# A change to a kernel

A Trainium2 kernel in raw Bass. Each change is traced through the code before it is run; then its result is given, and at the end why.

## The inputs

From the reference program:

~~~python
kernel_name = 'mk_xattn_ffn_d2_seqx_r4_82f186'
~~~

The reference program's inputs, by name, type and shape:

~~~text
x: float32 [4, 1024, 256]
ctx_1024: float32 [4, 77, 256]
mask_BxS2_ik0: int32 [4, 77]
L0_xattn_W_Q: float32 [256, 256]
L0_xattn_b_Q: float32 [256]
L0_xattn_W_K: float32 [256, 256]
L0_xattn_b_K: float32 [256]
L0_xattn_W_V: float32 [256, 256]
L0_xattn_b_V: float32 [256]
L0_xattn_W_O: float32 [256, 256]
L0_xattn_b_O: float32 [256]
L0_ffn_q_node_w: float32 [15, 256]
L0_ffn_q_node_b: float32 [15]
L0_ffn_q_w1: float32 [16, 256, 64]
L0_ffn_q_b1: float32 [16, 64]
L0_ffn_q_w2: float32 [16, 64, 256]
L0_ffn_q_b2: float32 [16, 256]
L0_ffn_k_node_w: float32 [15, 256]
L0_ffn_k_node_b: float32 [15]
L0_ffn_k_w1: float32 [16, 256, 64]
L0_ffn_k_b1: float32 [16, 64]
L0_ffn_k_w2: float32 [16, 64, 256]
L0_ffn_k_b2: float32 [16, 256]
L0_ffn_v_node_w: float32 [15, 256]
L0_ffn_v_node_b: float32 [15]
L0_ffn_v_w1: float32 [16, 256, 64]
L0_ffn_v_b1: float32 [16, 64]
L0_ffn_v_w2: float32 [16, 64, 256]
L0_ffn_v_b2: float32 [16, 256]
L1_xattn_q_w: float32 [256, 256]
L1_xattn_q_b: float32 [256]
L1_xattn_k_w: float32 [256, 256]
L1_xattn_k_b: float32 [256]
L1_xattn_v_w: float32 [256, 256]
L1_xattn_v_b: float32 [256]
L1_ffn_router_w: float32 [256, 8]
L1_ffn_router_b: float32 [8]
L1_ffn_w_c_fc: float32 [8, 256, 1024]
L1_ffn_b_c_fc: float32 [8, 1, 1024]
L1_ffn_w_gate: float32 [8, 256, 1024]
L1_ffn_b_gate: float32 [8, 1, 1024]
L1_ffn_w_c_proj: float32 [8, 1024, 256]
L1_ffn_b_c_proj: float32 [8, 1, 256]
~~~

## The kernel

This version passes the check below. Parts that the changes do not touch are left out, as marked.

~~~python
import concourse.bass as bass
from concourse import mybir
from contextlib import ExitStack
F32 = mybir.dt.float32
BF16 = mybir.dt.bfloat16
I32 = mybir.dt.int32
U32 = mybir.dt.uint32
ALU = mybir.AluOpType
ACT = mybir.ActivationFunctionType
AX = mybir.AxisListType
P = 128
B, SEQ, D = 4, 1024, 256
NT = B * SEQ // P
TPB = SEQ // P
GT = 4
DC = D // P
# ... lines 17 to 59 left out
def xattn_ffn_kernel(nc, x_in, ctx_in, mask_in, xa, ffn, moe, out):
    es = ExitStack()
    with es:
# ... lines 63 to 69 left out
        ident = sb("ident", [P, P])
# ... lines 71 to 81 left out
        wq = {L: sb(f"wq_{L}", [P, DC, D]) for L in "ac"}
        bq = {L: sb(f"bq_{L}", [P, DC]) for L in "ac"}
        bk = {L: sb(f"bk_{L}", [P, DC]) for L in "ac"}
        wo = sb("wo", [P, DC, D])
# ... lines 86 to 92 left out
        before = sb("before", [P, NT + 1, LEAVES3], BF16)
# ... lines 94 to 122 left out
        sorted_in, sorted_out = ([nc.dram_tensor(f"sorted_{d}{s}", [SET_ROWS, D], F32, kind="Internal").ap()
                                  for s in range(3)] for d in ("in", "out"))
        slots_in = nc.dram_tensor("slots_in", [SLOT_ROWS, D], F32, kind="Internal").ap()
        slots_out = nc.dram_tensor("slots_out", [EXPERTS * SLOTS, D], F32, kind="Internal").ap()
        with ExitStack() as r1:
# ... lines 128 to 137 left out
            sa = {
                "y": sb("y", [P, 2, D], scope=r1),
                "yT": sb("yT", [P, DC, GT * P], scope=r1),
                "qT": sb("qT", [P, 2, DC, GT * P], scope=r1),
# ... lines 142 to 146 left out
                "oT": sb("oT", [P, DC, P], scope=r1),
# ... lines 148 to 187 left out
        psO = pb("psO", [P, 512])
        psM = pb("psM", [P, 512])
# ... lines 190 to 199 left out
        N_ = {}
        for L in "ac":
            for n in ("yT_done", "yT_copied", "q_done", "q_copied", "scores_done", "shifted", "exp_done",
                      "prT_done", "prT_copied", "pv_done", "o_ready", "oT_done", "oT_copied", "wo_done",
                      "y_ready", "x_biased", "x_updated", "chain"):
                N_[L, n] = sem(f"{L}_{n}")
        for L in "bd":
# ... lines 207 to 210 left out
        for n in ("tr_done", "tr_copied", "scores_done", "bias_ready", "exp_done", "pT_done", "pT_copied", "pv_done",
                  "x_updated", "chain"):
# ... lines 213 to 228 left out
        def prep_sync(sp):
            sp.dma_start(ctx_sb[:], ctx_in.rearrange("b s d -> s b d")).then_inc(s_ctx, 16)
            for L in "ac":
                sp.dma_start(wk[L][:], xa[L]["wk"].rearrange("(c p) n -> p c n", p=P)).then_inc(s_w, 16)
                sp.dma_start(wv[L][:], xa[L]["wv"].rearrange("(c p) n -> p c n", p=P)).then_inc(s_w, 16)
                sp.dma_start(wq[L][:], xa[L]["wq"].rearrange("(c p) n -> p c n", p=P)).then_inc(s_w, 16)
            sp.dma_start(wo[:], xa["a"]["wo"].rearrange("(c p) n -> p c n", p=P)).then_inc(s_w, 16)
        def prep_loads_act(act):
            act.dma_start(x[:, 0:TPB, :], x_v[:, 0:TPB, :]).then_inc(s_x0, 16)
            for L in "ac":
                act.dma_start(bq[L][:], xa[L]["bq"]).then_inc(s_w, 16)
# ... lines 240 to 245 left out
        def prep_pool(pool):
            ch = Link(pool, s_poolc)
            ch(nc.gpsimd.memset(ident[:], 0.0))
            nc.gpsimd.affine_select(out=ident[:], in_=ident[:], compare_op=ALU.not_equal, fill=1.0, base=0,
                                    pattern=[[-1, P]], channel_multiplier=1).then_inc(s_ident, 1)
            ch(nc.gpsimd.memset(headsel[:], 1.0 / DK ** 0.5))
            ch(nc.gpsimd.affine_select(out=headsel[:], in_=headsel[:], compare_op=ALU.is_ge, fill=0.0, base=0,
                                       pattern=[[-DK, HH]], channel_multiplier=1))
            nc.gpsimd.affine_select(out=headsel[:], in_=headsel[:], compare_op=ALU.is_ge, fill=0.0, base=DK - 1,
                                    pattern=[[DK, HH]], channel_multiplier=-1).then_inc(s_hs, 1)
            nc.gpsimd.memset(mean128[:], 1.0 / P).then_inc(s_const, 1)
            for L in "ac":
                nc.gpsimd.memset(vb[L][:, :, :, DK:VW], 1.0).then_inc(s_const, 1)
            consts_pool(pool, ch)
            pool.wait_ge(s_hs, 1)
            key_blocks(pool, nc.gpsimd, "c", 2 * DC)
        def key_blocks(eng, e, L, copied):
            eng.wait_ge(p_kc, copied)
            for b in range(B):
                for j in range(DC):
                    e.tensor_tensor(
                        out=kb[L][:, b, j],
                        in0=kT[L][:, j, b * CTX:(b + 1) * CTX].unsqueeze(1).broadcast_to([P, HH, CTX]),
                        in1=headsel[:].unsqueeze(2).broadcast_to([P, HH, CTX]),
                        op=ALU.mult).then_inc(s_kb[L], 1)
        def prep_pe(pe):
            pe.wait_ge(s_ident, 1)
            pe.wait_ge(s_ctx, 16)
            for b in range(B):
                for c in range(DC):
                    i = nc.tensor.transpose(psS[:, c, 0, b * CTX:(b + 1) * CTX], ctx_sb[:, b, c * P:(c + 1) * P],
                                            ident[0:CTX, 0:CTX])
                    if b == B - 1:
                        i.then_inc(p_ctxT, 1)
            pe.wait_ge(s_w, 16 * N_W)
            pe.wait_ge(p_ctxTc, DC)
            for n, (L, j) in enumerate((L, j) for L in "ac" for j in range(DC)):
                for c in range(DC):
                    i = nc.tensor.matmul(psS[:, n // 2, n % 2, 0:B * CTX], wk[L][:, c, j * P:(j + 1) * P],
                                         ctxT[:, c, :], start=(c == 0), stop=(c == DC - 1))
                i.then_inc(p_k, 1)
            for n, (L, b) in enumerate((L, b) for L in "ac" for b in range(B)):
                if n >= 2:
                    pe.wait_ge(p_vc, n - 1)
                for c in range(DC):
                    i = nc.tensor.matmul(psT[0:CTX, n % 2, 0:D], ctxT[:, c, b * CTX:(b + 1) * CTX],
                                         wv[L][:, c, :], start=(c == 0), stop=(c == DC - 1))
                i.then_inc(p_v, 1)
        def prep_act(act):
            for c in range(DC):
                act.wait_ge(p_ctxT, c + 1)
                nc.scalar.copy(ctxT[:, c, :], psS[:, c, 0, 0:B * CTX]).then_inc(p_ctxTc, 1)
            act.wait_ge(s_w, 16 * N_W)
            for n, (L, j) in enumerate((L, j) for L in "ac" for j in range(DC)):
                act.wait_ge(p_k, n + 1)
                nc.scalar.activation(kT[L][:, j, :], psS[:, n // 2, n % 2, 0:B * CTX], ACT.Identity,
                                     bias=bk[L][:, j:j + 1]).then_inc(p_kc, 1)
        def prep_dve(dve):
            dve.wait_ge(s_mask, 16)
            nc.vector.tensor_scalar(neg[:].rearrange("p b s -> p (b s)"), mask_sb[:], 0, NEG,
                                    ALU.is_gt, ALU.mult).then_inc(s_neg, 1)
            dve.wait_ge(s_w, 16 * N_W)
            for n, (L, b) in enumerate((L, b) for L in "ac" for b in range(B)):
                dve.wait_ge(p_v, n + 1)
                nc.vector.tensor_tensor(
                    out=vb[L][:, b, :, 0:DK],
                    in0=psT[0:CTX, n % 2, 0:D].rearrange("p (h d) -> p h d", h=HEADS),
                    in1=bv_bc[L][:].rearrange("p (h d) -> p h d", h=HEADS), op=ALU.add).then_inc(p_vc, 1)
            dve.wait_ge(s_hs, 1)
            key_blocks(dve, nc.vector, "a", DC)
        def bodies(eng, step, chain=None, per=0):
            for k in range(STEPS):
                step(0, k, True, False)
            done = chain.base + chain.n if chain else 0
            with eng.Fori(1, B - 1) as b:
                if chain:
                    chain.restart(b * per + (done - per))
                for k in range(STEPS):
                    step(b, k, False, False)
                assert not chain or chain.n == per
            if chain:
# ... lines 327 to 375 stand in the diff
                        o = psS[:, k % 2, q, 0:HQ * CTX].rearrange("p (h s) -> p h s", h=HQ)
                        j = k % 2
                        lhs = sa["qT"][:, g, j, ((k // 2) % GT) * P:((k // 2) % GT + 1) * P]
                        m = nc.tensor.matmul(o, lhs, kb[L][:, b, j, q * HQ:(q + 1) * HQ, :],
                                             start=True, stop=(L == "a"))
                        if L == "c":
# ... lines 382 to 425 stand in the diff
                        if not (first and k < 2):
                            pe.wait_ge(N_[L, "prT_copied"], 2 * (n - 2) + q + 1)
                        for h in range(HQ):
                            m = nc.tensor.transpose(psT[0:CTX, q, h * P:(h + 1) * P],
                                                    sa["pr"][:, (k - 1) % 2, q * HQ + h, :], ident[:])
                        m.then_inc(N_[L, "prT_done"], 1)
                if k - 2 < STEPS and not (first and k < 2):
                    pe.wait_ge(N_[L, "prT_copied"], 2 * (n - 2) + 2)
                    if not (first and k < 3):
                        pe.wait_ge(N_[L, "o_ready"], n - 2)
                    bb = b if k >= 2 else b - 1
                    for h in range(HH):
# ... lines 438 to 461 stand in the diff
                n = STEPS * b + k
                if k - 1 < STEPS and not (first and k < 1):
# ... lines 464 to 479 stand in the diff
                    for q in range(2):
                        act.wait_ge(N_[L, "prT_done"], 2 * (n - 1) + q + 1)
# ... lines 482 to 493 stand in the diff
        def batch_rstd(ch):
            ch.wait()
            m_even, q_even, m_odd, q_odd = (stat[:, :, i] for i in (1, 2, 4, 5))
            v, t, r = nw[:, 0], nw[:, 1], rstd[:]
            ch.count(nc.vector.tensor_tensor(out=mean[:], in0=m_even, in1=m_odd, op=ALU.add))
            ch.count(nc.vector.tensor_tensor(out=t, in0=m_even, in1=m_odd, op=ALU.subtract))
            ch(nc.vector.tensor_tensor(out=v, in0=q_even, in1=q_odd, op=ALU.add))
            ch.count(nc.vector.tensor_scalar(mean[:], mean[:], 0.5, None, ALU.mult))
            ch(nc.vector.tensor_tensor(out=t, in0=t, in1=t, op=ALU.mult))
            ch(nc.vector.scalar_tensor_tensor(v, t, D / 4.0, v, ALU.mult, ALU.add))
            ch(nc.vector.tensor_scalar(v, v, 1.0 / D, EPS, ALU.mult, ALU.add))
            ch(nc.vector.tensor_scalar(r.bitcast(I32), v.bitcast(I32), -0.5, float(0x5F3759DF), ALU.mult, ALU.add))
            for _ in range(3):
                ch(nc.vector.tensor_tensor(out=t, in0=r, in1=r, op=ALU.mult))
                ch(nc.vector.scalar_tensor_tensor(t, t, -0.5, v, ALU.mult, ALU.mult))
                ch(nc.vector.scalar_tensor_tensor(r, t, 1.5, r, ALU.add, ALU.mult))
        LN_CHAIN = TPB + 8 + 9
        def normalise(dst, T, i):
            return nc.vector.tensor_scalar(dst, x[:, T, :], mean[:, i:i + 1], rstd[:, i:i + 1], ALU.subtract, ALU.mult)
        def xattn_dve(dve, L):
            ch = Link(dve, N_[L, "chain"])
            def norm_tile(b, g, i):
                T = GT * (2 * b + g) + i
                if not (isinstance(b, int) and b == 0 and g == 0 and i < 2):
                    dve.wait_ge(N_[L, "yT_done"], T - 1)
                normalise(sa["y"][:, i % 2, :], T, GT * (g % 2) + i).then_inc(N_[L, "y_ready"], 1)
            def step(b, k, first, last):
                n = STEPS * b + k
                if 3 <= k + (0 if first else 3) and k - 3 < STEPS:
                    par, tp, j = (k - 3) % 2, ((k - 3) // 2) % 2, (k - 3) % 2
                    dve.wait_ge(N_[L, "pv_done"], n - 2)
                    pv = psO[:, 0:HH * VW].rearrange("p (h d) -> p h d", h=HH)
                    ch(nc.vector.reciprocal(sa["rinv"][:, par, :], pv[:, :, DK]))
                    if j == 0 and not (first and k < 7):
                        dve.wait_ge(N_[L, "oT_done" if L == "a" else "x_updated"], TPB * b + (k - 3) // 2 - 1)
                    nc.vector.tensor_tensor(
                        out=sa["o"][:, tp, j * P:(j + 1) * P].rearrange("p (h d) -> p h d", h=HH),
                        in0=pv[:, :, 0:DK], in1=sa["rinv"][:, par, :].unsqueeze(2).broadcast_to([P, HH, DK]),
                        op=ALU.mult).then_inc(N_[L, "o_ready"], 1)
                if k < STEPS:
                    dve.wait_ge(N_[L, "scores_done"], n + 1)
                    s = psS[:, k % 2, :, 0:HQ * CTX].rearrange("p q (h s) -> p q h s", h=HQ)
                    mx = sa["mx"][:, k % 2, :].rearrange("p (q h) -> p q h", q=2)
                    ch(nc.vector.tensor_reduce(mx, s, AX.X, ALU.max))
                    if not (first and k < 2):
                        dve.wait_ge(N_[L, "prT_done"], 2 * (n - 2) + 2)
                    nc.vector.tensor_tensor(
                        out=sa["pr"][:, k % 2].rearrange("p (q h) s -> p q h s", q=2), in0=s,
                        in1=mx.unsqueeze(3).broadcast_to([P, 2, HQ, CTX]), op=ALU.subtract)\
                        .then_inc(N_[L, "shifted"], 1)
                if L == "a" and k % 2 == 1 and not (first and k < 7):
# ... lines 545 to 551 stand in the diff
                        dve.wait_ge(s_x, 16)
# ... lines 553 to 560 stand in the diff
                dve.wait_ge(N_["g", "x_updated"], NT)
            for T in range(TPB):
                tile_stats(ch, T, T)
# ... lines 564 to 569 stand in the diff
                with pool.Fori(0, NT) as T:
                    pool.wait_ge(N_["a", "y_ready"], T + 1)
                    nc.gpsimd.tensor_tensor(out=x[:, T, :], in0=x[:, T, :], in1=bo_bc[:], op=ALU.add)\
                        .then_inc(N_["a", "x_biased"], 1)
            else:
                with pool.Fori(0, NT // 2) as t2:
                    for u in range(2):
                        pool.wait_ge(N_["c", "o_ready"], 4 * t2 + 2 * u + 2)
                        nc.gpsimd.tensor_tensor(out=x[:, 2 * t2 + u, :], in0=x[:, 2 * t2 + u, :],
                                                in1=sa["o"][:, u, :], op=ALU.add).then_inc(N_["c", "x_updated"], 1)
        def route_sync(sp):
            sp.dma_start(nodew[:], ffn["node_w"].rearrange("(c p) n -> p c n", p=P)).then_inc(s_node, 16)
            sp.dma_start(nodeb[:], ffn["node_b"].partition_broadcast(P)).then_inc(s_node, 16)
            sp.dma_start(routerw[:], moe["router_w"].rearrange("(c p) n -> p c n", p=P)).then_inc(s_node, 16)
            sp.dma_start(routerb[:], moe["router_b"].partition_broadcast(P)).then_inc(s_node, 16)
            sp.wait_ge(s_zeros, 1)
            rows = zq[:, 0:ZR, :]
            n = P * ZR
            for buf in (*sorted_in, slots_in[0:SLOT_FILL, :]):
                for i in range(buf.shape[0] // n):
                    sp.dma_start(buf[i * n:(i + 1) * n, :].rearrange("(p r) d -> p r d", p=P), rows)\
                        .then_inc(s_zfill, 16)
        N_ZFILL = 16 * (3 * SET_ROWS + SLOT_FILL) // (P * ZR)
        def consts_pool(pool, ch):
            nc.gpsimd.memset(zq[:, 0:ZR, :], 0.0).then_inc(s_zeros, 1)
            ch(nc.gpsimd.memset(tri[:], 1.0))
            ch(nc.gpsimd.affine_select(out=tri[:], in_=tri[:], compare_op=ALU.is_ge, fill=0.0, base=0,
                                       pattern=[[1, P]], channel_multiplier=-1))
            ch(nc.gpsimd.memset(ones_bf[:], 1.0))
            ch(nc.gpsimd.memset(before[:, 0, :], 0.0))
            ch(nc.gpsimd.memset(ones_row[:], 1.0))
            for s in range(3):
                ch(nc.gpsimd.memset(set_leaf0[:, s, :], float(s % 2 * LEAVES)))
            ch(nc.gpsimd.iota(tile_row[:], pattern=[[P, SET_TILES]], base=0, channel_multiplier=0,
                              allow_small_or_imprecise_dtypes=True))
            ch(nc.gpsimd.iota(batch0[:], pattern=[[CAP, B]], base=0, channel_multiplier=0,
                              allow_small_or_imprecise_dtypes=True))
            ch(nc.gpsimd.iota(expert_id[:], pattern=[[1, EXPERTS]], base=0, channel_multiplier=0,
                              allow_small_or_imprecise_dtypes=True))
            nc.gpsimd.iota(trash[:], pattern=[[P * B, TOPK * TPB], [P, B]], base=ROW_TRASH, channel_multiplier=1,
                           allow_small_or_imprecise_dtypes=True).then_inc(s_tables, 1)
        def transposed_z(pe, L, T, k):
            for c in range(DC):
                m = nc.tensor.transpose(psT[:, k % 2, c * P:(c + 1) * P], zq[:, T, c * P:(c + 1) * P], ident[:])
            m.then_inc(N_[L, "zT_done"], 1)
        def route_pe(pe, L, w, width, wait_w):
            wait_w(pe)
            def scores(b, k, first):
                T = TPB * b + k
                pe.wait_ge(N_[L, "zT_copied"], T + 1)
                if k == 0 and not first:
                    pe.wait_ge(N_[L, "scores_used"], b)
                for c in range(DC):
                    m = nc.tensor.matmul(psO[:, k * width:(k + 1) * width], zT_of[L][:, k % 2, c, :], w[:, c, :],
                                         start=(c == 0), stop=(c == DC - 1))
                m.then_inc(N_[L, "node_done"], 1)
            def body(b, first):
                for k in range(TPB):
                    T = TPB * b + k
                    pe.wait_ge(N_[L, "z_ready"], T + 1)
                    if not (first and k < 2):
                        pe.wait_ge(N_[L, "zT_copied"], T - 1)
                    transposed_z(pe, L, T, k)
                    if k:
                        scores(b, k - 1, first)
                scores(b, TPB - 1, first)
            for b in range(B):
                body(b, b == 0)
        def route_act(act, L):
            def body(b, first):
                for k in range(TPB):
                    T = TPB * b + k
                    act.wait_ge(N_[L, "zT_done"], T + 1)
                    if not (first and k < 2):
                        act.wait_ge(N_[L, "node_done"], T - 1)
                    nc.scalar.copy(zT_of[L][:, k % 2], psT[:, k % 2, 0:D].rearrange("p (c t) -> p c t", c=DC))\
                        .then_inc(N_[L, "zT_copied"], 1)
            body(0, True)
            with act.Fori(1, B) as b:
                body(b, False)
# ... lines 650 to 656 left out
        def tree_dve(dve):
# ... lines 658 to 660 left out
            dve.wait_ge(N_["a", "x_updated"], NT)
            dve.wait_ge(s_tables, 1)
            ch(nc.vector.tensor_scalar(nodeb[:], nodeb[:], -1.0, None, ALU.mult))
            def body(b, first):
                route_norm(dve, ch, "b", b)
                dve.wait_ge(N_["b", "node_done"], TPB * (b + 1))
                ch(nc.vector.tensor_tensor(
                    out=bits[:].rearrange("p (t n) -> p t n", t=TPB),
                    in0=psO[:, 0:TPB * NODES3].rearrange("p (t n) -> p t n", t=TPB),
# ... lines 670 to 672 left out
                ch.count(nc.vector.tensor_scalar(p1[:, :, 0], bv[:, :, 0], -1.0, 1.0, ALU.mult, ALU.add))
# ... lines 674 to 685 left out
                for k in range(TPB):
                    T = TPB * b + k
                    i = nc.vector.tensor_tensor(out=before[:, T + 1, :], in0=before[:, T, :], in1=onehot[:, T, :], op=ALU.add)
# ... lines 689 to 700 left out
            ch(nc.vector.tensor_scalar(cnt_i[:], psO[:, 0:LEAVES3], float(P - 1), None, ALU.add))
            ch(nc.vector.tensor_scalar(cnt_i[:], cnt_i[:], 7, 7, ALU.arith_shift_right, ALU.logical_shift_left))
            ch(nc.vector.tensor_copy(padded[:], cnt_i[:]))
            for s in range(3):
                r = slice(s * LEAVES, (s + 1) * LEAVES)
                ch(nc.vector.tensor_tensor_scan(incl[:, r], ones_row[:, 0:LEAVES], padded[:, r], 0.0, ALU.mult, ALU.add))
            ch(nc.vector.tensor_tensor(out=base[:], in0=incl[:], in1=padded[:], op=ALU.subtract))
            ch(nc.vector.tensor_scalar(base[:], base[:], -1.0, None, ALU.add))
            for b in range(B):
                dve.wait_ge(N_["b", "rank_done"], 2 + b)
                r = psS[:, b // 2, b % 2, 0:TPB * LEAVES3].rearrange("p (t m) -> p t m", t=TPB)
                ch(nc.vector.tensor_tensor(out=rowt[:], in0=r, in1=base[:].unsqueeze(1).broadcast_to([P, TPB, LEAVES3]),
                                           op=ALU.add))
                ch(nc.vector.tensor_tensor(out=rowt[:], in0=rowt[:], in1=onehot[:, b * TPB:(b + 1) * TPB, :], op=ALU.mult))
                ch(nc.vector.tensor_reduce(rowf[:], rowt[:].rearrange("p t (s l) -> p s t l", s=3), AX.X, ALU.add))
# ... lines 716 to 719 left out
            ch(nc.vector.tensor_reduce(leaff[:], ends[:], AX.X, ALU.add))
            ch(nc.vector.tensor_scalar(leaff[:], leaff[:], float(LEAVES - 1), None, ALU.min))
            nc.vector.tensor_tensor(out=leaf_i[:].rearrange("p (s t) -> p s t", s=3), in0=leaff[:],
                                    in1=set_leaf0[:], op=ALU.add).then_inc(s_leaf, 1)
        def rank_pe(pe):
            pe.wait_ge(N_["b", "scores_used"], B)
            nc.tensor.matmul(psO[:, 0:LEAVES3], ones_bf[:], before[:, NT, :], start=True, stop=True)\
# ... lines 727 to 787 left out
        def ffn_sync(sp):
# ... lines 789 to 795 left out
            sp.wait_ge(N_["a", "x_updated"], NT)
# ... lines 797 to 826 left out
        def ffn_pe(pe):
            def step(it, u, first, last):
                i = it * FS + u
                if u < FS:
# ... lines 831 to 834 left out
                    for c in range(DC):
                        m = nc.tensor.transpose(psT[:, u % 2, c * P:(c + 1) * P], zt[:, u, c * P:(c + 1) * P], ident[:])
# ... lines 837 to 854 left out
        def ffn_act(act):
            def step(it, u, first, last):
                i = it * FS + u
                if u < FS:
# ... lines 859 to 861 left out
                    nc.scalar.copy(zT[:, u % 2], psT[:, u % 2, 0:D].rearrange("p (c t) -> p c t", c=DC))\
# ... lines 863 to 866 left out
                    nc.scalar.copy(w1s[:, u % WS, :], w1_of[:, bass.ds(r, 1), :].rearrange("p o n -> p (o n)"))
                    nc.scalar.copy(w2s[:, u % WS, :], w2_of[:, bass.ds(r, 1), :].rearrange("p o n -> p (o n)"))\
# ... lines 869 to 873 left out
        def ffn_dve(dve):
            def step(it, u, first, last):
                i = it * FS + u
                if u - 1 < FS and not (first and u < 1):
# ... lines 878 to 881 left out
                    nc.vector.tensor_scalar(hT[0:LEAF_W, (u - 1) % 2, :], psS[0:LEAF_W, 0, (u - 1) % 2, 0:P],
                                            w1s[0:LEAF_W, v, DC * LEAF_W:DC * LEAF_W + 1], 0.0, ALU.add, ALU.max)\
# ... lines 884 to 907 left out
        def sa_pe(pe):
            def transpose_tile(src, count_free):
                if count_free is not None:
                    pe.wait_ge(N_["g", "tr_copied"], count_free)
                for c in range(DC):
                    m = nc.tensor.transpose(psM[:, c * P:(c + 1) * P], src[:, c * P:(c + 1) * P], ident[:])
                m.then_inc(N_["g", "tr_done"], 1)
            def step(b, k, first, last):
                n = TPB * b + k
                if k < TPB:
# ... lines 918 to 926 left out
                    if k == 0 and not last:
                        pe.wait_ge(s_kgath, 16 * TPB * (b + 2))
                    transpose_tile(kg[:, k, :], 2 * n + TPB + 1)
                    if not (last and k == TPB - 1):
# ... lines 931 to 933 left out
                if k - 1 < TPB and not (first and k < 1):
                    pe.wait_ge(N_["g", "exp_done"], n)
                    for h in range(2):
                        if not (first and k < 2):
                            pe.wait_ge(N_["g", "pT_copied"], 2 * (n - 2) + h + 1)
                        for q in range(4):
                            m = nc.tensor.transpose(psT[:, h, q * P:(q + 1) * P],
                                                    pg[:, (k - 1) % 2, (4 * h + q) * P:(4 * h + q + 1) * P], ident[:])
                        m.then_inc(N_["g", "pT_done"], 1)
                if k - 2 < TPB and not (first and k < 2):
                    pe.wait_ge(N_["g", "pT_copied"], 2 * (n - 2) + 2)
                    if not (first and k < 3):
                        pe.wait_ge(N_["g", "x_updated"], n - 2)
# ... lines 947 to 949 left out
                    for q in range(8):
                        m = nc.tensor.matmul(psO[:, 0:D], pgT[:, k % 2, q, :], vg[:, bb % 2, q, :],
# ... lines 952 to 959 left out
        def sa_act(act):
            def copy_key(b, k, n):
                act.wait_ge(N_["g", "tr_done"], n)
                nc.scalar.copy(kTs[:, b % 2, :, k * P:(k + 1) * P],
                               psM[:, 0:D].rearrange("p (c t) -> p c t", c=DC)).then_inc(N_["g", "tr_copied"], 1)
            def copy_query(par, n):
                act.wait_ge(N_["g", "tr_done"], n)
                nc.scalar.copy(qTs[:, par], psM[:, 0:D].rearrange("p (c t) -> p c t", c=DC))\
                    .then_inc(N_["g", "tr_copied"], 1)
            def step(b, k, first, last):
                n = TPB * b + k
                if k - 1 < TPB and not (first and k < 1):
# ... lines 972 to 974 left out
                    nc.scalar.activation(pg[:, (k - 1) % 2, :], psS[:, (k - 1) % 2].rearrange("p h s -> p (h s)"),
                                         ACT.Exp, bias=nmax[:, (k - 1) % 2:(k - 1) % 2 + 1], scale=SA_SCALE,
                                         accum_out=psum_exp[:, (k - 1) % 4:(k - 1) % 4 + 1])\
                        .then_inc(N_["g", "exp_done"], 1)
                if k < TPB:
                    copy_key(b + 1, k, 2 * n + TPB + 2)
                    if not (last and k == TPB - 1):
                        copy_query((k + 1) % 2, 2 * n + TPB + 3)
                if k - 1 < TPB and not (first and k < 1):
                    if not (first and k < 3):
                        act.wait_ge(N_["g", "pv_done"], n - 2)
                    for h in range(2):
                        act.wait_ge(N_["g", "pT_done"], 2 * (n - 1) + h + 1)
                        nc.scalar.copy(pgT[:, (k - 1) % 2, 4 * h:4 * h + 4, :],
# ... lines 989 to 993 left out
        def sa_dve(dve):
            ch = Link(dve, N_["g", "chain"])
            def step(b, k, first, last):
# ... lines 997 to 1006 left out
                if k - 2 < TPB and not (first and k < 2):
# ... lines 1008 to 1010 left out
                    nc.vector.scalar_tensor_tensor(x[:, T, :], psO[:, 0:D], rsum[:, k % 2:k % 2 + 1], x[:, T, :],
                                                   ALU.mult, ALU.add).then_inc(N_["g", "x_updated"], 1)
# ... lines 1013 to 1021 left out
        def topk_dve(dve):
            ch = Link(dve, N_["d", "chain"])
            dve.wait_ge(N_["c", "x_updated"], NT)
            dve.wait_ge(s_node, 16 * 4)
            def body(b):
                route_norm(dve, ch, "d", b)
                dve.wait_ge(N_["d", "node_done"], TPB * (b + 1))
                nc.vector.tensor_tensor(
                    out=logit[:, bass.ds(b * TPB, TPB), :],
                    in0=psO[:, 0:TPB * EXPERTS].rearrange("p (t e) -> p t e", t=TPB),
                    in1=routerb[:].unsqueeze(1).broadcast_to([P, TPB, EXPERTS]), op=ALU.add)\
# ... lines 1033 to 1054 left out
            for q in range(TOPK * TPB - 1):
                i = nc.vector.tensor_tensor(out=ohb[:, q + 1], in0=ohb[:, q], in1=ohs[:, q], op=ALU.add)
# ... lines 1057 to 1061 left out
            ch(nc.vector.tensor_scalar(prob[:, 0, :], prob[:, 1, :], 1.0, None, ALU.add))
            ch(nc.vector.reciprocal(prob[:, 0, :], prob[:, 0, :]))
            ch(nc.vector.tensor_tensor(out=prob[:, 1, :], in0=prob[:, 1, :], in1=prob[:, 0, :], op=ALU.mult))
            for k in range(TOPK):
                ch.count(nc.vector.tensor_scalar(xrow[:, k * TPB:(k + 1) * TPB],
                                                 choice[:, :, k].rearrange("p (b t) -> p t b", b=B),
                                                 float(SLOTS), -1.0, ALU.mult, ALU.add))
            ch.wait()
            ch(nc.vector.tensor_tensor(out=xrow[:], in0=xrow[:], in1=batch0[:].unsqueeze(1).broadcast_to([P, TOPK * TPB, B]),
                                       op=ALU.add))
# ... lines 1072 to 1074 left out
            ch(nc.vector.tensor_reduce(rankf[:], rankt[:], AX.X, ALU.add))
            ch(nc.vector.scalar_tensor_tensor(xrow[:], rankf[:], float(CAP), xrow[:], ALU.min, ALU.add))
# ... lines 1077 to 1080 left out
            nc.vector.tensor_tensor(out=write_i[:], in0=xrow[:], in1=trash[:], op=ALU.add).then_inc(s_rows, 1)
# ... lines 1082 to 1100 left out
        def moe_sync(sp):
# ... lines 1102 to 1113 left out
            sp.wait_ge(N_["c", "x_updated"], NT)
# ... lines 1115 to 1124 left out
        def moe_pe(pe):
            NB = len(BLOCKS)
            def transposes(t, q, blk, first):
                if blk == 0:
                    pe.wait_ge(s_xload[q], 32 * (t + 1))
                for i in range(blk * 4, min(blk * 4 + 4, ROWT)):
# ... lines 1131 to 1134 left out
                    for c in range(DC):
                        m = nc.tensor.transpose(psT[:, i % 2, c * P:c * P + r], xr[0:r, q, i, c * P:(c + 1) * P], ident[0:r, 0:r])
                    m.then_inc(N_["e", "xT_done"], 1)
            def outputs(t, q, blk, first):
                for i in range(blk * 4, min(blk * 4 + 4, ROWT)):
# ... lines 1140 to 1146 left out
                    po = (psO, psM)[i % 2]
# ... lines 1148 to 1151 left out
            def body(t, first, last):
                for q in range(2):
                    for blk, (c0, w) in enumerate(BLOCKS):
# ... lines 1155 to 1159 left out
                        for m_ in range(HCH):
# ... lines 1161 to 1171 left out
                            if m_ == 4:
# ... lines 1173 to 1175 left out
                                elif not last:
                                    transposes(t + 1, 0, 0, False)
                if last:
# ... lines 1179 to 1182 left out
        def moe_act(act):
            NB = len(BLOCKS)
            def copies(t, q, blk):
                for i in range(blk * 4, min(blk * 4 + 4, ROWT)):
# ... lines 1187 to 1189 left out
                    nc.scalar.copy(xT[:, (q * NB + blk) % 2, :, (i % 4) * P:(i % 4) * P + r],
# ... lines 1191 to 1195 left out
            def body(t, first, last):
                for q in range(2):
                    for blk, (c0, w) in enumerate(BLOCKS):
                        pos = q * NB + blk
                        for m_ in range(HCH):
# ... lines 1201 to 1204 left out
                            nc.scalar.activation(hb[:, m_ % 2, 0:w], psS[:, m_ % 2, 0, 0:w], ACT.Identity,
                                                 bias=bcg[:, q, m_:m_ + 1]).then_inc(N_["e", "h_ready"], 1)
# ... lines 1207 to 1215 left out
                            if m_ == 4:
# ... lines 1217 to 1219 left out
                                elif not last:
                                    copies(t + 1, 0, 0)
                if last:
# ... lines 1223 to 1225 left out
        def moe_dve(dve):
            NB = len(BLOCKS)
            def outputs(t, q, blk, first):
                for i in range(blk * 4, min(blk * 4 + 4, ROWT)):
# ... lines 1230 to 1235 left out
                    nc.vector.tensor_tensor(out=yo[0:r, i % YS, :], in0=(psO, psM)[i % 2][0:r, 0:D], in1=bp[0:r, q, :],
                                            op=ALU.add).then_inc(N_["e", "o_copied"], 1)
            def body(t, first, last):
                for q in range(2):
                    for blk, (c0, w) in enumerate(BLOCKS):
                        pos = q * NB + blk
                        for m_ in range(HCH):
# ... lines 1243 to 1247 left out
                            nc.vector.scalar_tensor_tensor(hg[:, m_ % 2, 0:w], psS[:, m_ % 2, 1, 0:w],
                                                           bcg[:, q, HCH + m_:HCH + m_ + 1], hb[:, m_ % 2, 0:w],
                                                           ALU.add, ALU.mult).then_inc(N_["e", "gated"], 1)
# ... lines 1251 to 1253 left out
                if last:
                    outputs(t, 1, NB - 1, False)
            turns(dve, body)
            with dve.Fori(0, NT // GS) as g:
                for u in range(GS):
                    T = g * GS + u
                    dve.wait_ge(s_yload[u], 32 * (g + 1))
                    ch_fin = nc.vector.scalar_tensor_tensor(x[:, T, :], yg[:, u, 0, :], prob[:, 0, bass.ds(T, 1)], x[:, T, :],
                                                            ALU.mult, ALU.add)
                    ch_fin.then_inc(s_half, 1)
                    dve.wait_ge(s_half, T + 1)
                    nc.vector.scalar_tensor_tensor(x[:, T, :], yg[:, u, 1, :], prob[:, 1, bass.ds(T, 1)], x[:, T, :],
                                                   ALU.mult, ALU.add).then_inc(s_fin, 1)
# ... lines 1267 to 1340 left out
def kernel(**inputs):
# ... lines 1342 to 1346 left out
    def dram(name, a=None):
        a = np.ascontiguousarray(inputs[name] if a is None else a)
        arrays[f"in_{name}"] = a
        return nc.dram_tensor(f"in_{name}", a.shape, mybir.dt.from_np(a.dtype), kind="ExternalInput").ap()
    def weight(k, name, transposed=False):
# ... lines 1352 to 1354 left out
        if k in ("bq", "bk"):
            a = a.reshape(DC, P).T
        return dram(name, a)
    xa = {
        "a": {k: weight(k, f"L0_xattn_{n}") for k, n in (("wq", "W_Q"), ("bq", "b_Q"), ("wk", "W_K"), ("bk", "b_K"),
                                                    ("wv", "W_V"), ("bv", "b_V"), ("wo", "W_O"), ("bo", "b_O"))},
        "c": {k: weight(k, f"L1_xattn_{n}", transposed=True)
              for k, n in (("wq", "q_w"), ("bq", "q_b"), ("wk", "k_w"), ("bk", "k_b"), ("wv", "v_w"), ("bv", "v_b"))},
# ... lines 1363 to 1384 left out
    out = nc.dram_tensor("out", x_in.shape, F32, kind="ExternalOutput").ap()
# ... lines 1386 to 1388 left out
~~~

## The check

Each version is built for the chip and then run in the instruction-level simulator with its race detector on. The run must end, and the outputs must be finite and agree with the reference within bounds. A version can fail by a data race, a semaphore race, a deadlock, NaN or inf, wrong values, a read of memory that it has not written, or a refusal by the build. The simulator fills memory that was never written with NaN and refuses most reads of bytes that still belong to an earlier tile.

## Change 1, to the kernel above

~~~diff
--- before.py
+++ after.py
@@ -327,49 +327,48 @@
                 chain.restart(done + (B - 2) * per)
             for k in range(STEPS + DRAIN):
                 step(B - 1, k, False, True)
-        def front_use(k):
-            return {1: [(1, "y", 0)], 3: [(0, "y", 1), (1, "y", 2)], 5: [(0, "y", 3), (1, "q", 0)],
-                    7: [(0, "q", 1)]}.get(k % 8, [])
-        def front_pe(pe, L, b, g, kind, i):
-            G = 2 * b + g
-            if kind == "y":
-                T = GT * G + i
+        def query_piece(f):
+            return f % 2, (f - GT) // 2
+        def front_pe(pe, L, G, f, first=False):
+            if f < GT:
+                T = GT * G + f
                 pe.wait_ge(N_[L, "y_ready"], T + 1)
+                if f:
+                    pe.wait_ge(N_[L, "yT_copied"], T)
+                elif not first:
+                    pe.wait_ge(N_[L, "q_copied"], GT * G)
                 for c in range(DC):
-                    m = nc.tensor.transpose(psM[:, c * P:(c + 1) * P], sa["y"][:, i % 2, c * P:(c + 1) * P], ident[:])
+                    m = nc.tensor.transpose(psM[:, c * P:(c + 1) * P], sa["y"][:, f % 2, c * P:(c + 1) * P], ident[:])
                 m.then_inc(N_[L, "yT_done"], 1)
             else:
-                pe.wait_ge(N_[L, "yT_copied"], GT * G + GT)
+                j, h = query_piece(f)
+                if f == GT:
+                    pe.wait_ge(N_[L, "yT_copied"], GT * G + GT)
+                else:
+                    pe.wait_ge(N_[L, "q_copied"], GT * G + (f - GT))
                 for c in range(DC):
-                    m = nc.tensor.matmul(psM[:], wq[L][:, c, i * P:(i + 1) * P], sa["yT"][:, c, :],
+                    m = nc.tensor.matmul(psM[:, 0:2 * P], wq[L][:, c, j * P:(j + 1) * P],
+                                         sa["yT"][:, c, h * 2 * P:(h + 1) * 2 * P],
                                          start=(c == 0), stop=(c == DC - 1))
                 m.then_inc(N_[L, "q_done"], 1)
-        def front_act(act, L, b, g, kind, i):
-            G = 2 * b + g
-            if kind == "y":
-                T = GT * G + i
-                act.wait_ge(N_[L, "yT_done"], T + 1)
-                nc.scalar.copy(sa["yT"][:, :, i * P:(i + 1) * P],
+        def front_act(act, L, G, g2, f):
+            if f < GT:
+                act.wait_ge(N_[L, "yT_done"], GT * G + f + 1)
+                nc.scalar.copy(sa["yT"][:, :, f * P:(f + 1) * P],
                                psM[:, 0:D].rearrange("p (c t) -> p c t", c=DC)).then_inc(N_[L, "yT_copied"], 1)
             else:
-                act.wait_ge(N_[L, "q_done"], 2 * G + i + 1)
-                nc.scalar.activation(sa["qT"][:, g % 2, i, :], psM[:], ACT.Identity,
-                                     bias=bq[L][:, i:i + 1]).then_inc(N_[L, "q_copied"], 1)
+                j, h = query_piece(f)
+                act.wait_ge(N_[L, "q_done"], GT * G + (f - GT) + 1)
+                nc.scalar.activation(sa["qT"][:, g2, j, h * 2 * P:(h + 1) * 2 * P], psM[:, 0:2 * P], ACT.Identity,
+                                     bias=bq[L][:, j:j + 1]).then_inc(N_[L, "q_copied"], 1)
         def xattn_pe(pe, L):
-            def m_free(front_y, front_q, outs):
-                if front_y is not None:
-                    pe.wait_ge(N_[L, "yT_copied"], front_y)
-                if front_q is not None:
-                    pe.wait_ge(N_[L, "q_copied"], front_q)
-                if outs is not None:
-                    pe.wait_ge(N_[L, "x_updated"], outs)
             def step(b, k, first, last):
                 n = STEPS * b + k
                 drain = k >= STEPS
                 if not drain:
                     g = k // 8
-                    if k % 8 == 0:
-                        pe.wait_ge(N_[L, "q_copied"], 2 * (2 * b + g) + 2)
+                    if k % 4 == 0:
+                        pe.wait_ge(N_[L, "q_copied"], GT * (2 * b + g) + (2 if k % 8 == 0 else 4))
                     if not (first and k < 2):
                         pe.wait_ge(N_[L, "shifted"], n - 1)
                     for q in range(2):
@@ -382,44 +381,18 @@
                             m = nc.tensor.matmul(o, mean128[:], neg[:, b, :].unsqueeze(1).broadcast_to([P, HQ, CTX]),
                                                  start=False, stop=True)
                     m.then_inc(N_[L, "scores_done"], 1)
-                fronts = [] if (last and k >= 8) else front_use(k)
-                def slot(s):
-                    for sl, kind, i in fronts:
-                        if sl == s:
-                            G = 2 * b + k // 8 + 1
-                            if kind == "y" and i > 0:
-                                m_free(GT * G + i, None, None)
-                            if kind == "q" and i == 1:
-                                m_free(None, 2 * G + 1, None)
-                            if L == "a" and not (first and k < 7):
-                                m_free(None, None, TPB * b + (k - 1 - 6) // 2 + 1)
-                            front_pe(pe, L, b, k // 8 + 1, kind, i)
-                    if L == "a" and k % 2 == 0 and not (first and k < 6) :
-                        T = TPB * b + (k - 6) // 2
-                        if s == 0:
-                            if not (last and k >= 10):
-                                G = 2 * b + (k - 1) // 8 + 1
-                                kk = (k - 1) % 8
-                                if kk == 7:
-                                    m_free(None, 2 * G + 2, None)
-                                elif kk == 5:
-                                    m_free(None, 2 * G + 1, None)
-                                else:
-                                    m_free(GT * G + (1 if kk == 1 else 3), None, None)
-                            if not (first and k < 8):
-                                m_free(None, None, T)
-                            pe.wait_ge(N_[L, "o_ready"], 2 * T + 2)
-                            for c in range(DC):
-                                m = nc.tensor.transpose(psM[:, c * P:(c + 1) * P],
-                                                        sa["o"][:, ((k - 6) // 2) % 2, c * P:(c + 1) * P], ident[:])
-                            m.then_inc(N_[L, "oT_done"], 1)
-                        else:
-                            pe.wait_ge(N_[L, "oT_copied"], T + 1)
-                            for c in range(DC):
-                                m = nc.tensor.matmul(psM[:, 0:D], sa["oT"][:, c, :], wo[:, c, :],
-                                                     start=(c == 0), stop=(c == DC - 1))
-                            m.then_inc(N_[L, "wo_done"], 1)
-                slot(0)
+                if not (last and k >= 8):
+                    front_pe(pe, L, 2 * b + k // 8 + 1, k % 8)
+                out_tile = L == "a" and k % 2 == 0 and not (first and k < 6)
+                T = TPB * b + (k - 6) // 2
+                if out_tile:
+                    pe.wait_ge(N_[L, "o_ready"], 2 * T + 2)
+                    if not (first and k < 8):
+                        pe.wait_ge(N_[L, "oT_copied"], T)
+                    for c in range(DC):
+                        m = nc.tensor.transpose(psM[:, D + c * P:D + (c + 1) * P],
+                                                sa["o"][:, ((k - 6) // 2) % 2, c * P:(c + 1) * P], ident[:])
+                    m.then_inc(N_[L, "oT_done"], 1)
                 if k - 1 < STEPS and not (first and k < 1):
                     pe.wait_ge(N_[L, "exp_done"], n)
                     for q in range(2):
@@ -438,24 +411,24 @@
                         m = nc.tensor.matmul(psO[:, h * VW:(h + 1) * VW], sa["prT"][:, k % 2, h, :],
                                              vb[L][:, bb, (k % 2) * HH + h, :], start=True, stop=True)
                     m.then_inc(N_[L, "pv_done"], 1)
-                slot(1)
+                if out_tile:
+                    pe.wait_ge(N_[L, "oT_copied"], T + 1)
+                    if not (first and k < 8):
+                        pe.wait_ge(N_[L, "x_updated"], T)
+                    for c in range(DC):
+                        m = nc.tensor.matmul(psO[:, D:2 * D], sa["oT"][:, c, :], wo[:, c, :],
+                                             start=(c == 0), stop=(c == DC - 1))
+                    m.then_inc(N_[L, "wo_done"], 1)
             if L == "a":
                 pe.wait_ge(s_ident, 1)
             else:
                 pe.wait_ge(N_["g", "tr_copied"], TPB + 2 * NT)
-            for i in range(GT):
-                if i:
-                    m_free(i, None, None)
-                front_pe(pe, L, 0, 0, "y", i)
-            for i in range(DC):
-                if i:
-                    m_free(None, 1, None)
-                front_pe(pe, L, 0, 0, "q", i)
+            for f in range(8):
+                front_pe(pe, L, 0, f, f == 0)
             pe.wait_ge(s_kb[L], B * DC)
             pe.wait_ge(p_vc, 2 * B)
             pe.wait_ge(s_const, 3)
             pe.wait_ge(s_neg, 1)
-            pe.wait_ge(N_[L, "q_copied"], DC)
             bodies(pe, step)
         def xattn_act(act, L):
             def step(b, k, first, last):
@@ -464,16 +437,12 @@
                     act.wait_ge(N_[L, "shifted"], n)
                     pr = sa["pr"][:, (k - 1) % 2].rearrange("p h s -> p (h s)")
                     nc.scalar.activation(pr, pr, ACT.Exp).then_inc(N_[L, "exp_done"], 1)
-                def slot(s):
-                    for sl, kind, i in ([] if (last and k >= 8) else front_use(k)):
-                        if sl == s:
-                            front_act(act, L, b, k // 8 + 1, kind, i)
-                    if s == 0 and L == "a" and k % 2 == 0 and not (first and k < 6):
-                        T = TPB * b + (k - 6) // 2
-                        act.wait_ge(N_[L, "oT_done"], T + 1)
-                        nc.scalar.copy(sa["oT"][:], psM[:, 0:D].rearrange("p (c t) -> p c t", c=DC))\
-                            .then_inc(N_[L, "oT_copied"], 1)
-                slot(0)
+                if not (last and k >= 8):
+                    front_act(act, L, 2 * b + k // 8 + 1, (k // 8 + 1) % 2, k % 8)
+                if L == "a" and k % 2 == 0 and not (first and k < 6):
+                    act.wait_ge(N_[L, "oT_done"], TPB * b + (k - 6) // 2 + 1)
+                    nc.scalar.copy(sa["oT"][:], psM[:, D:2 * D].rearrange("p (c t) -> p c t", c=DC))\
+                        .then_inc(N_[L, "oT_copied"], 1)
                 if k - 1 < STEPS and not (first and k < 1):
                     if not (first and k < 3):
                         act.wait_ge(N_[L, "pv_done"], n - 2)
@@ -482,12 +451,9 @@
                         nc.scalar.copy(sa["prT"][:, (k - 1) % 2, q * HQ:(q + 1) * HQ, :],
                                        psT[0:CTX, q, :].rearrange("p (h t) -> p h t", h=HQ))\
                             .then_inc(N_[L, "prT_copied"], 1)
-                slot(1)
             act.wait_ge(s_w, 16 * N_W)
-            for i in range(GT):
-                front_act(act, L, 0, 0, "y", i)
-            for i in range(DC):
-                front_act(act, L, 0, 0, "q", i)
+            for f in range(8):
+                front_act(act, L, 0, 0, f)
             bodies(act, step)
         def tile_stats(ch, T, i):
             ch.count(nc.vector.bn_stats(stat[:, i, :], x[:, T, :]))
@@ -545,7 +511,7 @@
                     T = TPB * b + (k - 7) // 2
                     dve.wait_ge(N_[L, "wo_done"], T + 1)
                     dve.wait_ge(N_[L, "x_biased"], T + 1)
-                    nc.vector.tensor_tensor(out=x[:, T, :], in0=psM[:, 0:D], in1=x[:, T, :], op=ALU.add)\
+                    nc.vector.tensor_tensor(out=x[:, T, :], in0=psO[:, D:2 * D], in1=x[:, T, :], op=ALU.add)\
                         .then_inc(N_[L, "x_updated"], 1)
                 if k < TPB and not last:
                     if L == "a" and k == 0:
@@ -553,8 +519,8 @@
                     tile_stats(ch, TPB * (b + 1) + k, k)
                 if k == TPB - 1 and not last:
                     batch_rstd(ch)
-                if k % 8 < GT and not (last and k >= 8):
-                    norm_tile(b, k // 8 + 1, k % 8)
+                if (k + 1) % 8 < GT and not (last and k + 1 >= 8):
+                    norm_tile(b, (k + 1) // 8 + 1, (k + 1) % 8)
             if L == "a":
                 dve.wait_ge(s_x0, 16)
             else:
@@ -564,6 +530,7 @@
             batch_rstd(ch)
             for i in range(GT):
                 norm_tile(0, 0, i)
+            norm_tile(0, 1, 0)
             bodies(dve, step, ch, per=2 * STEPS + LN_CHAIN)
         def xattn_pool(pool, L):
             if L == "a":
~~~

### Trace

1. Hunks in order.
 - The front moves to eight pieces per group: f 0..3 transposes y, and f 4..7 makes half-width query pieces in psM[:, 0:256]. q_done and q_copied now count 4 per group.
 - The scores' q_copied wait changes, and it is now made at k%4==0.
 - The m_free waits and both slot(s) calls go. The output transpose moves to psM[:, 256:512].
 - The output product moves to psO[:, 256:512].
 - The prologue becomes eight front calls on PE and on ACT. ACT copies from psM[:, D:2D].
 - DVE adds from psO[:, D:2D]. norm_tile runs one step ahead, with norm_tile(0, 1, 0) before the bodies.

2. Do the y counts meet? Before the bodies DVE makes T = 0..3 and T = 4, so y_ready = 5. PE step 0 has G = 1, f = 0, T = 4 and waits for 5. DVE steps 0, 1, 2 make T = 5, 6, 7, used by PE steps 1, 2, 3. DVE step 7 has (k+1)//8+1 = 2 and makes T = 8 after `batch_rstd` in the same step, so it uses the new statistics; PE step 8 waits for 9. Step 15 makes tile 0 of group 3, with index GT*(3%2)+0 = 4. In the last batch DVE stops at k+1 >= 8 and PE at k >= 8. The counts agree.

3. Can y slots be overwritten early? T = 4 uses slot 0 and waits `yT_done` 3, which means T = 2 has been read. T = 5 waits 4, and T = 10 at DVE step 9 waits 9, supplied by PE step 8. PE step 8 needs only DVE step 7. This closes with no cycle.

4. Query pieces: f = 4,5,6,7 gives (j,h) = (0,0),(1,0),(0,1),(1,1). f = 4 waits yT_copied 4G+4, and later pieces wait q_copied 4G+1, +2, +3. The next f = 0 waits q_copied 4(G+1), so psM[:, 0:256] is free and yT has been consumed. Shapes: two 128-column stationary slices, 256 moving columns, 256 output columns. That is legal and within one bank.

5. Scores: k = 0 waits q_copied 4*0+2, covering columns 0:256 for both j, which k = 0..3 read. k = 4 waits 4. k = 8 waits 4*1+2 = 6, from ACT steps 4 and 5; k = 12 waits 8, from steps 6 and 7. ACT writes qT[1] in steps 4..7 of a batch while scores read qT[0]. The earlier readers of qT[1] precede the q matmul on PE, whose completion ACT awaits. Correct.

6. Does the output pipeline deadlock? At first-batch k = 6, T = 0: o_ready 2 comes from DVE step 4. ACT step 6 supplies oT_copied 1 before its prT copies, and PE has issued the oT transpose before the prT transposes. DVE step 7 waits wo_done 1 from PE step 6. At k = 8, x_updated 1 comes from DVE step 7. A middle trip, b = 1, k = 0: T = 5, and x_updated 5 comes from the previous DVE step 15. The last one, b = 3, k = 20: T = 31, wo_done 32, then DVE k = 21. No wait points forward.

7. Is any byte shared? psM front uses columns 0..255 and oT uses 256..511. oT is reused only after oT_copied T. In psO the pv columns are 0:HH*VW. DK*HH is 128 from the two 128-wide halves of `sa["o"]`; VW is defined in lines left out, but index DK must lie inside it. The printed slices are meant to sit below 256, and a width above that cannot be shown here. The product waits x_updated T before rewriting. `start=True` clears written-bits in the whole bank, but each c pair runs contiguously on PE and every pv head is a single start/stop matmul, so no open group is lost.

8. Bytes are not the whole question. psM is `[P, 512]` of 4-byte values, 2 KiB, exactly one bank. The Trainium skill's PSUM page states that two engines in one bank and quadrant at once collide even at disjoint columns, and that ordering must be by bank. What orders ACT's read of psM[:, 0:256] against PE's write of psM[:, 256:512]?

9. First batch, k = 8. PE waits y_ready 9, yT_done-side conditions and q_copied 8, transposes tile 8 into psM[:, 0:256] and increments yT_done to 9. Next on PE come only `pe.wait_ge(N_[L, "o_ready"], 2 * T + 2)` with value 4 and `pe.wait_ge(N_[L, "oT_copied"], T)` with value 1. Both come from earlier steps (DVE step 6, ACT step 6). PE then transposes into psM[:, 256:512]. ACT, released by yT_done 9, runs its copy of psM[:, 0:D]. Neither waits for the other; yT_copied 9 is awaited by PE only at step 9. The removed lines `m_free(GT * G + (1 if kk == 1 else 3), None, None)` and its siblings were the waits that held PE here. The pair is unordered.

10. The same on k = 6: the front is the q matmul f = 6, and ACT's `activation` reads psM[:, 0:2P] against the oT transpose that waits only o_ready 2. This is the first trip that has it. In the other direction, at k = 7 PE's f = 7 matmul waits q_copied 4+3, and ACT's oT copy follows that activation on its queue. PE has waited oT_copied 1 in step 6, so that side is closed.

11. psO, also one bank. At k = 6 PE increments pv_done for item 4 (count 5), then waits oT_copied 1 and writes psO[:, 256:512]. DVE step 7 waits pv_done 5 and runs `reciprocal` on psO[:, 0:...]. Nothing holds it until wo_done, which it awaits only later in the step, so PE's write and DVE's read may overlap. Then PE step 7's pv waits, of DVE's work, only for o_ready 5, which DVE step 7 gives before it reads psO[:, D:2D] for x. PE can write pv in the bank that DVE reads. x_updated 1 is awaited only at PE step 8.

12. Other places: ACT reading bias `bq[L][:, j:j + 1]` is per partition and loaded under s_w. s_kb, p_vc, s_const and s_neg waits remain. The dropped q_copied wait is replaced by the one at k = 0. SBUF does not grow.

13. Forecast: values, counts and progress hold. The faults are the unordered bank accesses of steps 9 to 11, first met at k = 6 of layer a in psM between PE's transpose and ACT's read, with psO following in the same step. The bytes are disjoint, so the failure rests on the check treating a bank as the unit, which its race class includes.

Verdict before the run: it fails with a data race (chance of passing: 22 in 100).

### Result

The version failed with a data race.

~~~text
PsumBankConflict: PSUM bank conflict (core 0): Activation READ(psM) and the earlier PE WRITE(psM) both use PSUM bank 7, partitions 0-31, and nothing orders them: the earlier instruction is PE instruction #150 and engine Activation is only synchronized with PE instructions through #148.
Prior Instruction I-10777 :  PE Matmult out=[dt.float32@psM_set+384:[[512, 128], [1, 128]]] in=[dt.float32@ident_set:[[128, 128], [1, 128]], dt.float32@o_set+128:[[512, 128], [1, 128]]] start_tensor_calc=True stop_tensor_calc=True is_transpose=True tile_size=(128, 128) tile_position=(0, 0)  update:S[a_oT_done]++1
Current Instruction I-1912 : ACT Activation wait:S[a_q_done]>=7 out=[dt.float32@qT_set+1280:[[2048, 128], [1, 256]]] in=[dt.float32@psM_set:[[512, 128], [1, 256]], dt.float32@bq_a_set:[[2, 128], [1, 1]], 1, 0] func=ActivationFunctionType.Identity  update:S[a_q_copied]++1
~~~

## Trying a fix

Step 10 found this pair: PE #150 writes psM+384 for `oT_done` while Activation, behind `a_q_done` 7, reads columns 0:256; Activation knows PE only through #148. Repair must order each bank turn, including the last batch's k = 8 and step 11's psO directions.

~~~diff
--- before.py
+++ after.py
@@ -388,4 +388,10 @@
                 if out_tile:
                     pe.wait_ge(N_[L, "o_ready"], 2 * T + 2)
+                    if last and k >= 8:
+                        pe.wait_ge(N_[L, "q_copied"], GT * (2 * b + 2))
+                    elif k % 8 < GT:
+                        pe.wait_ge(N_[L, "yT_copied"], GT * (2 * b + k // 8 + 1) + k % 8 + 1)
+                    else:
+                        pe.wait_ge(N_[L, "q_copied"], GT * (2 * b + k // 8 + 1) + k % 8 - GT + 1)
                     if not (first and k < 8):
                         pe.wait_ge(N_[L, "oT_copied"], T)
@@ -407,4 +413,6 @@
                     if not (first and k < 3):
                         pe.wait_ge(N_[L, "o_ready"], n - 2)
+                    if L == "a" and k % 2 == 1 and not (first and k < 7):
+                        pe.wait_ge(N_[L, "x_updated"], TPB * b + (k - 7) // 2 + 1)
                     bb = b if k >= 2 else b - 1
                     for h in range(HH):
@@ -414,4 +422,5 @@
                 if out_tile:
                     pe.wait_ge(N_[L, "oT_copied"], T + 1)
+                    pe.wait_ge(N_[L, "o_ready"], STEPS * B if last and k - 2 >= STEPS else n - 1)
                     if not (first and k < 8):
                         pe.wait_ge(N_[L, "x_updated"], T)
~~~

ACT finishes each front read before the output transpose. DVE finishes its pv reads before the output product, and its x read before the next pv. At k = 6 the counts are q_copied 11 - 4 = 7 for G = 1 and o_ready 5; the drain caps o_ready at 64. Each supplier precedes any wait on the blocked PE work, so no cycle appears. The remaining risk is the unprinted VW and DRAIN, or another hidden bank pair. Chance of passing: 86 in 100.

The patched version passed the check.

The run confirms the forecast under the check; the patched version was not run on a chip. The patch cures the fault: each change of user in either bank is now awaited. It gives up the overlap of ACT's front read with the output transpose, and of DVE's reads with PE's work in psO. The psO waits and the k = 8 wait were not tested alone. The older `x_updated` T wait is now needed only at k = 20.

## Why change 1 failed

The deciding rule is on the Trainium skill's PSUM page and in the message: accesses by two engines must be ordered by bank and quadrant, not by bytes. Before the change, the `m_free` waits, with the plain waits on `yT_copied`, `q_copied` and `oT_copied`, made PE await the last reader of psM at each handover, and the output product stayed out of psO. A chip would be harmed too when the accesses overlap, since the page measures TensorE write against ScalarE read as `PSUM_COLLISION`, disjoint columns included.

The trace in hindsight. The forecast was right. Step 10 decided it, naming the reported pair and trip; step 8 supplied the bank rule. Step 9's "yT_done-side conditions" is false: before tile 8 PE waits `y_ready` 9 and `q_copied` 8, and no `yT_done`. Its k = 8 pair is real but comes later. Step 3's "PE step 8 needs only DVE step 7" holds for the transpose of tile 8, not for the whole step: the pv product of PE step 8 waits `o_ready` 6, which DVE step 8 gives. Its finding of no cycle stands. Step 7 rested on the unprinted VW. The result settles that the checker takes the bank as the unit, the doubt in step 13. Step 11's psO fault follows from the code, but no run reported it: the patched version orders psM and psO together.

To carry over. When a change splits one PSUM bank by columns between two pipelines and drops the waits between them, check that any two accesses by different engines to the same bank and quadrant, reads and writes alike and whatever their columns, are ordered, directly or through a chain of waits.
